# A change to a kernel

A Trainium2 kernel in raw Bass. Each change is traced through the code before it is run; then its result is given, and at the end why.

## The inputs

The reference program's inputs, by name, type and shape:

~~~text
L0_attn_hidden_states: float32 [8, 256, 128]
L0_attn_Wq: float32 [128, 128]
L0_attn_Wk: float32 [128, 128]
L0_attn_Wv: float32 [128, 128]
L0_attn_Wb: float32 [4, 128]
L0_attn_qconv_w: float32 [128, 4]
L0_attn_kconv_w: float32 [128, 4]
L0_attn_vconv_w: float32 [128, 4]
L0_attn_fir_short_w: float32 [4, 32, 3]
L0_attn_fir_long_w: float32 [4, 32, 63]
L0_attn_gate_w1: float32 [256, 160]
L0_attn_gate_b1: float32 [256]
L0_attn_gate_w2: float32 [16, 256]
L0_attn_log_temp: float32 [4]
L0_attn_base_bias: float32 [4, 4]
L0_attn_floor_raw: float32 [4, 4]
L0_attn_onorm_w: float32 [32]
L0_attn_Wo: float32 [128, 128]
L0_ffn_Wg: float32 [128, 8]
L0_ffn_W11: float32 [8, 128, 256]
L0_ffn_W12: float32 [8, 128, 256]
L0_ffn_W2: float32 [8, 256, 128]
~~~

## The kernel

This version passes the check below. Parts that the changes do not touch are left out, as marked.

~~~python
from contextlib import ExitStack
import concourse.bass as bass
from concourse import mybir
F32 = mybir.dt.float32
F32R = mybir.dt.float32r
ALU = mybir.AluOpType
ACT = mybir.ActivationFunctionType
AX = mybir.AxisListType
P = 128
B, L, D = 8, 256, 128
H, DH = 4, 32
C = 32
NPAIR = B // 2
TOK = 2 * L
NT = TOK // P
M = TOK // C
NC = L // C
HB = C // 2
KS, KL = 3, 63
LAGS = 3
NP = 4
HID = 256
E, FF = 8, 256
FC = FF // P
A1_VEC, A2_VEC, MIX_VEC, A1_POOL, B_VEC = 6, 22, 5, 28, 16
ONES_READY, PADS_READY, ALL_CONSTS = 1, 7, 33
WARM = 18
FIR_FIRST = 20
def gv(*halves):
    return [(what, i) for i in halves for what in ("gate", "sig", "value", "fuse")]
def y(e):
    return [("y", e), ("add", e)]
def dgv(i):
    return [(what, i) for what in ("dgate", "dsig", "dvalue")]
START = [("t16t", 0), ("conv", 0), ("mix0", 1), ("t16", 0), ("y_out", 0), *dgv(10), ("mix1", 1), ("dfuse", 10),
# ... lines 36 to 39 left out
SCAN = [[("ln_cen", 1), ("ln_sq", 1), ("dy", 6), *dgv(14), ("dadd", 6), ("ln_var", 1), ("conv", 3)],
# ... lines 41 to 50 left out
TAIL = [("delta", 0), ("fuse", 6), ("centre", 2), ("spread", 1), ("square", 2), ("y", 1), ("gate", 7), ("sig", 7),
        ("value", 7), ("hidden_x", 0), ("spread", 2), ("fuse", 7), ("stats", 0), ("gate", 8), ("sig", 8),
        ("gelu_set", 0), ("hidden_s", 0), ("add", 1), ("value", 8), ("y", 2), ("gelu", 0), ("exp_set", 0), ("fuse", 8),
        ("logits", 0), ("add", 2), ("y", 3), ("gate", 9), ("exp_in", 0), ("exp", 0), ("sig", 9), ("value", 9),
        ("softmax", 0), ("fuse", 9), ("add", 3)]
rest = [("fir", channel) for channel in range(FIR_FIRST, DH)]
for items in SCAN[:-1]:
    if rest and not any(what == "g" for what, _ in items):
        items.append(rest.pop(0))
assert not rest
SCAN[6].append(("split", 0))
SCAN[9].append(("reload", 0))
SCAN[12].append(("split", 1))
LAST_TAIL = TAIL + [("mix0", 0), ("gate", 10), ("sig", 10), ("value", 10), ("mix1", 0), ("fuse", 10), ("gate", 11),
                    ("sig", 11), ("value", 11), ("mix2", 0), ("mix_sq", 0), ("y", 4), ("fuse", 11), ("gate", 12),
                    ("sig", 12), ("value", 12), ("scale0", 0), ("add", 4), ("fuse", 12), ("y", 5), ("gate", 13),
                    ("sig", 13), ("value", 13), ("add", 5), ("scale1", 0), ("fuse", 13)]
ALONE = [("out", 1), ("dgate", 14), ("dsig", 14), ("dvalue", 14), ("ln_cen", 1), ("ln_sq", 1), ("dy", 6),
         ("dfuse", 14), ("dgate", 15), ("dsig", 15), ("dvalue", 15), ("ln_var", 1), ("dadd", 6), ("dfuse", 15),
         ("ln_out", 1), ("x2t", 1), ("dy", 7), ("dadd", 7), ("dstore", 0), ("router", 1), ("weigh", 0), *gv(0, 1, 2, 3)]
for expert in range(E):
    ALONE += [*y(expert), *gv(*(i for i in (2 * expert + 4, 2 * expert + 5) if i < E * FC))]
PATHS = (0, 3, 1, 2)
def build(nc, x, early, taps_row, late, toep_in, w11, w12, w2, out):
    ctx = ExitStack()
    with ctx:
        def sb(name, *shape):
            return ctx.enter_context(nc.sbuf_tensor(name, [P, *shape], F32))
        def sem(name):
            return ctx.enter_context(nc.semaphore(name))
        def parts(room, *widths):
            at = 0
            for w in widths:
                yield room[:, at:at + w]
                at += w
# ... lines 86 to 112 left out
        before, after = sb("before", E, E), sb("after", E, E)
# ... lines 114 to 128 left out
        t16 = sb("t16", M, C)
        kn, q_t, attn_t = (taps_room[:, TOK * k:TOK * k + TOK].rearrange("p (m c) -> p m c", c=C) for k in range(3))
        vb = sb("vb", M, DH)
# ... lines 132 to 151 left out
        x2t, x2_hi, x2_lo = sb("x2t", TOK), sb("x2_hi", TOK), sb("x2_lo", TOK)
# ... lines 153 to 158 left out
        ps = [ctx.enter_context(nc.psum_tensor(f"ps{i}", [P, 512], F32)) for i in range(8)]
        GATE, VALUE, YB = (5, 0), (6, 1), 7
        FIR = (2, 3, 5, 6)
        a_d = nc.dram_tensor("a_d", [M, P, C], F32).ap()
        t_d = nc.dram_tensor("t_d", [M, P, C], F32).ap()
# ... lines 164 to 176 left out
        s_ready = [sem(f"s_ready{n}") for n in range(NC - 1)]
        def freed(eng, name, value):
            if value > 0:
                eng.wait_ge(s[name], value)
        def chained(eng, name, t, total):
            count = [0]
            def link(ins, n=1):
                count[0] += n
                ins.then_inc(s[name], 1)
                eng.wait_ge(s[name], t * total + count[0])
            def end():
                assert count[0] == total, (name, count[0])
            link.end = end
            return link
        def pipeline(body):
            for b in range(-1, NPAIR):
                of = [pair if 0 <= pair < NPAIR else None for pair in (b + 2, b + 1, b, b - 1)]
                body(*of)
# ... lines 195 to 197 left out
        def mixed(t, b, last):
            return t if not last else None if t is None else b
        PARTS = (slice(0, NT), slice(NT, 2 * B))
        @block.sync
        def _(sp):
            sp.dma_start(x_sb[:, 0:NT, :], x_d[:, 0:NT, :]).then_inc(s["x_first_loaded"], 16)
            sp.dma_start(early_sb[:, :], early).then_inc(s["early_loaded"], 16)
            sp.dma_start(taps_room[:, :], taps_row.partition_broadcast(P)).then_inc(s["early_loaded"], 16)
            sp.dma_start(late_sb[:, :], late).then_inc(s["late_loaded"], 16)
            sp.dma_start(x_sb[:, NT:2 * B, :], x_d[:, NT:2 * B, :]).then_inc(s["x_rest_loaded"], 16)
            sp.dma_start(toep_room[:, :], toep_in).then_inc(s["toep_loaded"], 16)
            sp.wait_ge(s["ln_ms"], 2)
            sp.dma_start(w2_sb[:], w2.rearrange("e (c p) d -> p (e c) d", p=P)).then_inc(s["expert_loaded"], 16)
            def first(u):
                sp.wait_ge(s["a_ready"], u + 1)
                sp.dma_start(a_d.rearrange("m p j -> p m j"), a_hc[:, :, :]).then_inc(s["a_stored"], 16)
                sp.wait_ge(s["a_stored"], u * 16 + 16)
                blocks = a_d.rearrange("m (h k i) j -> k (m h) i j", h=H, k=2)
                for k in range(2):
                    sp.dma_start(a_it[64 * k:64 * k + 64, :, :],
                                 blocks[k, :, :, HB * k:HB * k + HB]).then_inc(s["a_items"], 16)
                if u == 0:
                    sp.wait_ge(s["zeros_ready"], 1)
                    sp.dma_start(t_d.rearrange("m p j -> p m j"), t16[:, :, :]).then_inc(s["t_zeroed"], 16)
                    sp.wait_ge(s["t_zeroed"], 16)
                sp.wait_ge(s["t_items"], u + 1)
                tblocks = t_d.rearrange("m (h k i) j -> k (m h) i j", h=H, k=2)
                for k in range(2):
                    sp.dma_start(tblocks[k, :, :, HB * k:HB * k + HB],
                                 t_it[64 * k:64 * k + 64, :, :]).then_inc(s["t_stored"], 16)
                freed(sp, "y_done", u)
                freed(sp, "t16t_ready", u)
                sp.wait_ge(s["t_stored"], u * 32 + 32)
                sp.dma_start(t16[:, :, :], t_d.rearrange("m p j -> p m j")).then_inc(s["t16_loaded"], 16)
            first(0)
            sp.wait_ge(s["v_ready"], NPAIR)
            sp.wait_ge(s["short_ready"], NPAIR)
            sp.dma_start(raw, w11.rearrange("e d f -> d e f")).then_inc(s["raw_loaded"], 16)
            for u in range(1, NPAIR):
                first(u)
        @block.gpsimd
        def _(pool):
            count = [0]
            def link(ins):
                count[0] += 1
                ins.then_inc(s["pool_consts"], 1)
                pool.wait_ge(s["pool_consts"], count[0])
# ... lines 245 to 248 left out
            link(pool.affine_select(out=ident[:], in_=ones[:], compare_op=ALU.is_equal, fill=0.0, base=0,
                                    pattern=[[-1, P]], channel_multiplier=1))
            pool.memset(t16[:], 0.0).then_inc(s["zeros_ready"], 1)
            def ln_power(g):
                pool.wait_ge(s["ln_ms"], g + 1)
                part = PARTS[g]
                pool.tensor_tensor(st[:, 2, part], st[:, 1, part], mh[:, part], ALU.pow).then_inc(s["ln_rs"], 1)
# ... lines 256 to 277 left out
            def norms(u):
                pool.wait_ge(s["ms_ready"], u + 1)
                for a in (1, 0):
                    pool.tensor_tensor(rn[:, a, :], ss[:, a, :], mh[:, 0:M], ALU.pow).then_inc(s["rn_ready"], 1)
# ... lines 282 to 306 left out
            def mix_norm(t):
                pool.wait_ge(s["om_ready"], t + 1)
                pool.tensor_tensor(g1[:, :], gm[:, :], mh[:, 0:M], ALU.pow).then_inc(s["orn_ready"], 1)
# ... lines 310 to 321 left out
            first(0)
            pipeline(body)
        def two_banks(p, i):
            return p >= 2 or 4 <= i < (10, E * FC)[p]
        def bank_of(p, i):
            return i % 2 if two_banks(p, i) else 0
        def units_before(p, i):
            same = [p * E * FC + i - j for j in range(1, p * E * FC + i + 1)]
            same = [g for g in same if bank_of(*divmod(g, E * FC)) == bank_of(p, i)]
            return same[0] + 1 if same else 0
        def out_bank(p, e):
            return (YB, 2)[e % 2] if p == NPAIR - 1 else YB
        OUT_AFTER, X2T_AFTER = 6, 7
        @block.tensor
        def _(pe):
            def heads(bank, col, n, lhs, rhs, **kw):
                for h in range(H):
                    q = slice(C * h, C * h + C)
                    ins = pe.matmul(bank[q, col:col + n], lhs(q), rhs(q), skip_group_check=True, **kw)
                return ins
            def chunks(ms, bank, n, lhs, rhs):
                for m in ms:
                    ins = heads(bank(m), n * m % 512, n, lambda q: lhs(q, m), lambda q: rhs(q, m),
                                start=True, stop=True)
                return ins
            def held():
                pe.wait_ge(s["pool_consts"], PADS_READY)
# ... lines 349 to 352 left out
            def turn(i):
                pe.wait_ge(s["xn_ready"], min(i, 1) + 1)
                for j in range(NT):
                    ins = pe.transpose(ps[i][:, P * j:P * j + P], xn[:, NT * i + j, :], ident[:, :])
                ins.then_inc(s["xt_done"], 1)
            def project_v(i):
                pe.wait_ge(s["w_scaled"], 13)
                pe.wait_ge(s["xt_copied"], i + 1)
                for k in range(4):
                    ins = pe.matmul(ps[4 + i][:, :], wvc[:, k, :], xnp[:, 2 * i:2 * i + 2, k:k + L],
                                    start=(k == 0), stop=(k == 3))
                ins.then_inc(s["v_proj"], 1)
# ... lines 365 to 376 left out
            def project(u):
                for part in range(4):
                    conv(u, part)
            def project_beta(u):
                pe.wait_ge(s["w_scaled"], 9)
                pe.wait_ge(s["k_silu"], u + 1)
                pe.matmul(ps[1][:, :], wbe[:, :, :], xnp[:, bass.ds(u * 2, 2), KS:KS + L],
                          start=True, stop=True).then_inc(s["beta_done"], 1)
            def scores(u1, half):
                if half == 0:
                    held()
                    pe.wait_ge(s["kq_ready"], u1)
                    pe.wait_ge(s["q_silu"], u1)
                    pe.wait_ge(s["b_tanh"], u1)
                ins = chunks(range(8 * half, 8 * half + 8), lambda m: ps[m // 8], 64, lambda q, m: kq_t[q, 0, m, :],
                             lambda q, m: kq_t[q, :, m, :])
                ins.then_inc(s["g_done"], 1)
            def long_filter(c):
                for lag in range(LAGS):
                    ins = heads(ps[FIR[c // 8]], c % 8 * B * NC, B * NC,
                                lambda q: toep[q, c, C * lag:C * lag + C],
                                lambda q: v_hc[q, :, 2 - lag:2 - lag + NC, c],
                                start=(lag == 0), stop=(lag == LAGS - 1))
                if c % 8 == 7:
                    ins.then_inc(s["fir_done"], 1)
# ... lines 402 to 413 left out
            project_v(3)
            pe.wait_ge(s["v_ready"], NPAIR)
            pe.wait_ge(s["toep_loaded"], 16)
            for c in range(FIR_FIRST):
                long_filter(c)
            pe.wait_ge(s["long_ready"], 2)
            def expert_product(bank, high, low, i):
                cols = (slice(None), i // FC, slice(P * (i % FC), P * (i % FC) + P))
                for k, (a, c) in enumerate(((high, x2_hi), (low, x2_hi), (high, x2_lo))):
                    ins = pe.matmul(bank[:, :], a[cols].bitcast(F32R), c[:, :].bitcast(F32R), start=(k == 0), stop=(k == 2))
                return ins
            def body(u, t, b, c):
                u1 = None if u is None else u + 1
                (t1, t_16) = (None, None) if t is None else (t + 1, t * 16 + 16)
                def gate(i, p=b):
                    if p is None:
                        return
                    if i == 0:
                        pe.wait_ge(s["w_split"], 4)
                        pe.wait_ge(s["x2_split"], p * 2 + 2)
                    elif u is not None and two_banks(p, i) and not two_banks(p, i - 1):
                        pe.wait_ge(s["attn_ready"], u + 1)
                    freed(pe, "sg_ready", units_before(p, i))
                    expert_product(ps[GATE[bank_of(p, i)]], w11_sb, w11_lo, i).then_inc(s["gate_done"], 1)
                def value(i, p=b):
                    if p is None:
                        return
                    freed(pe, "fu_ready", units_before(p, i))
                    expert_product(ps[VALUE[bank_of(p, i)]], w12_sb, w12_lo, i).then_inc(s["val_done"], 1)
                def down(e, p=b):
                    if p is None:
                        return
                    pe.wait_ge(s["fu_ready"], p * E * FC + FC * e + FC)
                    yb = ps[out_bank(p, e)]
                    if e == 0:
                        pe.wait_ge(s["r_in"], p + 1)
                    if e == OUT_AFTER and p < NPAIR - 1:
                        pe.wait_ge(s["x1_ready"], p + 2)
                    if e == X2T_AFTER and p < NPAIR - 1:
                        pe.wait_ge(s["x2t_ready"], p + 2)
                    freed(pe, "acc_done", p * E + e - (p == NPAIR - 1 and e > 0))
                    for j in range(NT):
                        for f in range(FC):
                            ins = pe.matmul(yb[:, P * j:P * j + P], fu[:, e % 2, f, P * j:P * j + P],
                                            w2_sb[:, FC * e + f, :], start=(f == 0), stop=(f == FC - 1))
                    ins.then_inc(s["y2_done"], 1)
                def later(step):
                    return lambda i: step(i, c)
                def g_half(half):
                    if u is not None:
                        scores(u1, half)
                def fir(c):
                    if b is None:
                        long_filter(c)
                def hidden_x(_):
                    if t is not None:
                        pe.wait_ge(s["delta_ready"], t + 1)
                        for k in range(2):
                            pe.matmul(ps[2 + k][:, :], w1x[:, P * k:P * k + P], xnp[:, bass.ds(t * 2, 2), KS:KS + L],
                                      start=True, stop=False)
                def hidden_s(_):
                    if t is not None:
                        pe.wait_ge(s["stats_ready"], t + 1)
                        for k in range(2):
                            pe.matmul(ps[2 + k][:, :], w1s[:, P * k:P * k + P],
                                      stats_t[:, :, :].rearrange("p m t -> p (m t)"),
                                      start=False, stop=True).then_inc(s["hmid_done"], 1)
                def logits(_):
                    if t is not None:
                        pe.wait_ge(s["hm_ready"], t * 2 + 2)
                        for k in range(2):
                            ins = pe.matmul(ps[4][:, :], w2e[:, k, :, :].rearrange("p h j -> p (h j)"), hm[:, k, :],
                                            start=(k == 0), stop=(k == 1))
                        ins.then_inc(s["lg_done"], 1)
                def output(_):
                    if b is not None:
                        if c is not None:
                            pe.wait_ge(s["acc_done"], c * E + OUT_AFTER)
                        pe.wait_ge(s["ot_ready"], b + 1)
                        for j in range(NT):
                            ins = pe.matmul(ps[YB][:, P * j:P * j + P], o_t[:, P * j:P * j + P], wo_sb,
                                            start=True, stop=True)
                        ins.then_inc(s["wo_done"], 1)
                def project_qk(part):
                    if u is not None:
                        conv(u, part)
                def beta_out(_):
                    if u is not None:
                        project_beta(u)
                def t16_off(_):
                    if t is not None:
                        held()
                        freed(pe, "ex_in", t)
                        pe.wait_ge(s["aoff_ready"], t1)
                        pe.wait_ge(s["t16_loaded"], t_16)
                        chunks(range(M), lambda m: ps[4], 32, lambda q, m: a_off_t[q, m, :],
                               lambda q, m: t16[q, m, :]).then_inc(s["y_done"], 1)
                def t32(_):
                    if t is not None:
                        held()
                        pe.wait_ge(s["y_ready"], t1)
                        pe.wait_ge(s["t16t_ready"], t1)
                        chunks(range(M), lambda m: ps[2], 32, lambda q, m: y_sb[q, m, :],
                               lambda q, m: t16_t[q, m, :]).then_inc(s["t32_done"], 1)
                def w(_):
                    if t is not None:
                        held()
                        pe.wait_ge(s["t32_ready"], t1)
                        pe.wait_ge(s["kb_ready"], t1)
                        chunks(range(M), lambda m: ps[3], 32, lambda q, m: kb[q, m, :],
                               lambda q, m: t32_t[q, m, :]).then_inc(s["w_done"], 1)
                def x2t_turn(_):
                    if b is not None:
                        pe.wait_ge(s["xn2_ready"], b + 1)
                        if c is not None:
                            pe.wait_ge(s["acc_done"], c * E + X2T_AFTER)
                        for j in range(NT):
                            ins = pe.transpose(ps[YB][:, P * j:P * j + P], cen2[:, j, :], ident[:, :])
                        ins.then_inc(s["x2t_done"], 1)
                def router(_):
                    if b is not None:
                        pe.wait_ge(s["expert_loaded"], 16)
                        pe.wait_ge(s["x2t_ready"], b + 1)
                        freed(pe, "acc_done", b * E)
                        for j in range(NT):
                            ins = pe.matmul(ps[YB][:, E * j:E * j + E], x2t[:, P * j:P * j + P], wg_sb,
                                            start=True, stop=True)
                        ins.then_inc(s["r_done"], 1)
                steps = {"gate": gate, "value": value, "y": down, "g": g_half, "fir": fir, "hidden_x": hidden_x,
                         "hidden_s": hidden_s, "logits": logits, "out": output, "conv": project_qk, "beta": beta_out,
                         "t16": t16_off, "t32": t32, "w": w, "x2t": x2t_turn, "router": router,
                         "dgate": later(gate), "dvalue": later(value), "dy": later(down)}
                def run(items):
                    for what, i in items:
                        if what in steps:
                            steps[what](i)
                if t is None:
                    return run(ALONE)
                run(START)
                for n in range(NC):
                    if t is not None:
                        held()
                        if n == 0:
                            pe.wait_ge(s["w_ready"], t1)
                            pe.wait_ge(s["vb_ready"], t1)
                            pe.wait_ge(s["moved"], t1)
                        else:
                            pe.wait_ge(s_ready[n - 1], t1)
                        for k in range(2):
                            m = k * NC + n
                            ins = heads(ps[4], DH * k, DH, lambda q: t32_t[q, m, :], lambda q: vb[q, m, :],
                                        start=True, stop=(n == 0))
                            if n:
                                ins = heads(ps[4], DH * k, DH, lambda q: wneg_t[q, m, :], lambda q: s_sb[q, k, :],
                                            start=False, stop=True)
                        ins.then_inc(s["u_done"], 1)
                    run(SCAN[2 * n])
                    if t is not None:
                        held()
                        pe.wait_ge(u_ready[n], t1)
                        if n < NC - 1:
                            for k in range(2):
                                m = k * NC + n
                                ins = heads(ps[3], DH * k, DH, lambda q: kn[q, m, :], lambda q: u_sb[q, k, :],
                                            start=(n == 0 and k == 0), stop=(n == NC - 2))
                            ins.then_inc(s["s_done"], 1)
                        for k in range(2):
                            m = k * NC + n
                            if n:
                                heads(ps[2], DH * m, DH, lambda q: q_t[q, m, :], lambda q: s_sb[q, k, :],
                                      start=True, stop=False)
                            ins = heads(ps[2], DH * m, DH, lambda q: attn_t[q, m, :], lambda q: u_sb[q, k, :],
                                        start=(n == 0), stop=True)
                        ins.then_inc(s["o_done"], 1)
                    run(SCAN[2 * n + 1])
                run(TAIL if u is not None else LAST_TAIL)
            pipeline(body)
        @block.scalar
        def _(act):
            half = "p (b l) -> p b l"
            def turn(i):
                act.wait_ge(s["xt_done"], i + 1)
                act.activation(xnp[:, 2 * i:2 * i + 2, KS:KS + L], ps[i][:, :].rearrange(half, b=2),
                               ACT.Copy).then_inc(s["xt_copied"], 1)
            act.wait_ge(s["pool_consts"], PADS_READY)
            for g in range(2):
                act.wait_ge(s["ln_cen"], g + 1)
                act.activation(xsq[:, PARTS[g], :], xn[:, PARTS[g], :], ACT.Square).then_inc(s["ln_sq"], 1)
                if g == 0:
                    turn(0)
            def project_v(i):
                act.wait_ge(s["v_proj"], i + 1)
                if i >= 2:
                    act.wait_ge(s["v_ready"], i - 1)
                    act.wait_ge(s["short_ready"], i - 1)
                act.activation(vf[i % 2][:, :, 2:2 + L], ps[4 + i][:, :].rearrange(half, b=2),
                               ACT.Silu).then_inc(s["v_silu"], 1)
                act.wait_ge(s["v_silu"], i + 1)
                act.activation(sf[i % 2], vf[i % 2][:, :, 0:L], ACT.Copy,
                               scale=fs_sb[:, 0:1]).then_inc(s["short_first"], 1)
            bank = "p (m t) -> p m t"
            def k_silu(u):
                act.wait_ge(s["k_done"], u + 1)
                act.activation(kf[:, :, :], ps[1][:, :].rearrange(bank, m=M), ACT.Silu).then_inc(s["k_silu"], 1)
            def q_silu(u):
                act.wait_ge(s["q_done"], u + 1)
                act.activation(qf[:, :, :], ps[0][:, :].rearrange(bank, m=M), ACT.Silu).then_inc(s["q_silu"], 1)
            def qk_squares(u):
                act.wait_ge(s["qk_ready"], u * 2 + 2)
                act.activation(qk_sq[:, :, :, :], qk_hc[:, :, :, :], ACT.Square).then_inc(s["qk_squared"], 1)
            def project(u):
                k_silu(u)
                q_silu(u)
                qk_squares(u)
            def project_beta(u):
                act.wait_ge(s["beta_done"], u + 1)
                act.activation(tb[:, :, :], ps[1][:, :].rearrange(bank, m=M), ACT.Tanh, scale=0.5).then_inc(s["b_tanh"], 1)
# ... lines 631 to 644 left out
            def long_out(c):
                act.wait_ge(s["fir_done"], c + 1)
                act.activation(long_hc[:, :, 8 * c:8 * c + 8].rearrange("p m c -> p c m"),
                               ps[FIR[c]][:, :].rearrange("p (c m) -> p c m", c=8), ACT.Copy).then_inc(s["long_ready"], 1)
            for c in range(FIR_FIRST // 8):
                long_out(c)
            def body(u, t, b, c):
                def gate(i, p=b):
                    if p is None:
                        return
                    act.wait_ge(s["gate_done"], p * E * FC + i + 1)
                    freed(act, "fu_ready", p * E * FC + i - 1)
                    act.activation(sg[:, i % 2, :], ps[GATE[bank_of(p, i)]][:, :], ACT.Silu).then_inc(s["sg_ready"], 1)
                def reload(_):
                    if b is None:
                        act.wait_ge(s["w_split"], 2)
                        act.dma_start(raw, w12.rearrange("e d f -> d e f")).then_inc(s["raw_loaded"], 16)
                def fir(c):
                    if b is None and c % 8 == 7:
                        long_out(c // 8)
                def delta(_):
                    if t is not None:
                        act.wait_ge(s["o_done"], t * NC + NC)
                        act.activation(delta_hc[:, :, :], ps[2][:, :].rearrange("p (m d) -> p m d", m=M),
                                       ACT.Copy).then_inc(s["delta_ready"], 1)
                def square(p):
                    if t is not None:
                        act.wait_ge(s["cen_ready"], t * NP + PATHS.index(p) + 1)
                        act.activation(psq[:, p, :, :], pcen[:, p, :, :], ACT.Square).then_inc(s["psq_ready"], 1)
                def hidden(_):
                    if t is not None:
                        for k in range(2):
                            act.wait_ge(s["hmid_done"], t * 2 + k + 1)
                            act.activation(hm[:, k, :], ps[2 + k][:, :], ACT.Gelu,
                                           bias=b1_sb[:, k:k + 1]).then_inc(s["hm_ready"], 1)
                def table(k, function):
                    def step(_):
                        if t is not None:
                            act.activation(table_out[:, 2 * t + k:2 * t + k + 1], ones[:, 0:1], function)
                    return step
                def exp_in(_):
                    if t is not None:
                        act.wait_ge(s["ex_in"], t + 1)
                        act.activation(pr[:, :, :], lb[:, :, :], ACT.Exp, scale=temp[:, 1:2]).then_inc(s["ex_out"], 1)
                def mix_sq(last):
                    pair = mixed(t, b, last)
                    if pair is not None:
                        act.wait_ge(s["mix_ready"], pair + 1)
                        act.activation(psq[:, 0, :, :], oh[:, :, :], ACT.Square).then_inc(s["osq_ready"], 1)
                def moved(_):
                    if t is not None:
                        act.wait_ge(s["attn_ready"], t + 1)
                        act.activation(kn[:, :, :], kn_next[:, :, :], ACT.Copy)
                        act.activation(q_t[:, :, :], kq_t[:, 1, :, :], ACT.Copy)
                        act.activation(attn_t[:, :, :], attn_next[:, :, :], ACT.Copy).then_inc(s["moved"], 1)
                def beside(step):
                    return lambda _: step(u) if u is not None else None
                def tanh(_):
                    if u is not None:
                        project_beta(u)
                def y_out(_):
                    if t is not None:
                        act.wait_ge(s["y_done"], t + 1)
                        act.activation(y_sb[:, :, :], ps[4][:, :].rearrange(bank, m=M), ACT.Copy).then_inc(s["y_ready"], 1)
                def w_out(_):
                    if t is not None:
                        act.wait_ge(s["w_done"], t + 1)
                        act.activation(wneg_t[:, :, :], ps[3][:, :].rearrange(bank, m=M), ACT.Copy,
                                       scale=-1.0).then_inc(s["w_ready"], 1)
                def ln_sq(_):
                    if b is not None:
                        act.wait_ge(s["b_cen"], b + 1)
                        act.activation(sq2[:, :, :], cen2[:, :, :], ACT.Square).then_inc(s["b_sq"], 1)
                def x2t_out(_):
                    if b is not None:
                        act.wait_ge(s["x2t_done"], b + 1)
                        act.activation(x2t[:, :], ps[YB][:, :], ACT.Copy).then_inc(s["x2t_ready"], 1)
                def router(_):
                    if b is not None:
                        act.wait_ge(s["r_in"], b + 1)
                        act.activation(rt[:, :, :], rs[:, :, :], ACT.Exp).then_inc(s["r_ex"], 1)
                steps = {"reload": reload, "sig": gate, "fir": fir, "delta": delta, "square": square, "gelu": hidden, "exp": exp_in, "gelu_set": table(0, ACT.Gelu), "exp_set": table(1, ACT.Exp),
# ... lines 727 to 729 left out
                         "dstore": lambda _: store(c)}
                def run(items):
                    for what, i in items:
                        if what in steps:
                            steps[what](i)
                def store(p):
                    if p is not None:
                        act.wait_ge(s["acc_done"], p * E + E)
                        act.dma_start(out_d[:, bass.ds(p * NT, NT), :], x1_two[p % 2][:, :, :]).then_inc(s["out_stored"], 16)
                if t is None:
                    run(ALONE)
                    return store(b)
                run(START)
                for n in range(NC):
                    if t is not None:
                        act.wait_ge(s["u_done"], t * NC + n + 1)
                        if n:
                            act.wait_ge(s["o_done"], t * NC + n)
                        act.activation(u_sb[:, :, :], ps[4][:, 0:2 * DH].rearrange("p (b d) -> p b d", b=2),
                                       ACT.Copy).then_inc(u_ready[n], 1)
                    run(SCAN[2 * n])
                    if t is not None and n < NC - 1:
                        act.wait_ge(s["s_done"], t * (NC - 1) + n + 1)
                        if n:
                            act.wait_ge(s["o_done"], t * NC + n + 1)
                        act.activation(s_sb[:, :, :], ps[3][:, 0:2 * DH].rearrange("p (b d) -> p b d", b=2),
                                       ACT.Copy).then_inc(s_ready[n], 1)
                    run(SCAN[2 * n + 1])
                run(TAIL if u is not None else LAST_TAIL)
            pipeline(body)
            act.wait_ge(s["out_stored"], 16 * NPAIR)
        @block.vector
        def _(dve):
            def flat(a):
                return a.rearrange("p m c -> p (m c)")
            def scaled(dst, src, k):
                for j in range(4):
                    dve.tensor_tensor(dst[:, j, :], src, taps[:, k, j, :], ALU.mult).then_inc(s["w_scaled"], 1)
            norm = chained(dve, "v_vec", 0, 4 + 2 * NPAIR)
            def centre(g):
                part = PARTS[g]
                xt = x_sb[:, part, :]
                dve.wait_ge(s[("x_first_loaded", "x_rest_loaded")[g]], 16)
                norm(dve.tensor_reduce(st[:, 0, part], xt, AX.X, ALU.add))
                dve.scalar_tensor_tensor(xn[:, part, :], st[:, 0, part].unsqueeze(2).to_broadcast([P, part.stop - part.start, D]),
                                         -1.0 / D, xt, ALU.mult, ALU.add).then_inc(s["ln_cen"], 1)
            def variance(g):
                v = st[:, 1, PARTS[g]]
                dve.wait_ge(s["ln_sq"], g + 1)
                norm(dve.tensor_reduce(v, xsq[:, PARTS[g], :], AX.X, ALU.add))
                dve.tensor_scalar(v, v, 1.0 / D, 1e-5, ALU.mult, ALU.add).then_inc(s["ln_ms"], 1)
            def normal(g):
                part = PARTS[g]
                rows = xn[:, part, :]
                dve.wait_ge(s["ln_rs"], g + 1)
                dve.tensor_tensor(rows, rows, st[:, 2, part].unsqueeze(2).to_broadcast([P, part.stop - part.start, D]),
                                  ALU.mult).then_inc(s["xn_ready"], 1)
# ... lines 787 to 797 left out
            def project_v(i):
                v = vf[i % 2]
                dve.wait_ge(s["v_silu"], i + 1)
                for b in range(2):
                    ins = dve.transpose(v_hc[:, 2 * i + b, 2:2 + NC, :].rearrange("p n c -> p (n c)"), v[:, b, 2:2 + L])
                ins.then_inc(s["v_ready"], 1)
            def short_v(i):
                v, f = vf[i % 2], sf[i % 2]
                dve.wait_ge(s["short_first"], i + 1)
                norm(dve.scalar_tensor_tensor(f, v[:, :, 1:1 + L], fs_sb[:, 1:2], f, ALU.mult, ALU.add))
                norm(dve.scalar_tensor_tensor(f, v[:, :, 2:2 + L], fs_sb[:, 2:3], f, ALU.mult, ALU.add))
                dve.transpose(short_hc[:, M * i:M * i + M, :].rearrange("p m d -> p (m d)"),
                              f.rearrange("p b l -> p (b l)")).then_inc(s["short_ready"], 1)
            def k_hc(u):
                dve.wait_ge(s["k_silu"], u + 1)
                dve.transpose(flat(qk_hc[:, 1, :, :]), flat(kf[:, :, :])).then_inc(s["qk_ready"], 1)
            def q_hc(u):
                dve.wait_ge(s["q_silu"], u + 1)
                dve.transpose(flat(qk_hc[:, 0, :, :]), flat(qf[:, :, :])).then_inc(s["qk_ready"], 1)
            def norms(u, chain):
                dve.wait_ge(s["qk_squared"], u + 1)
                chain(dve.tensor_reduce(ss[:, :, :], qk_sq[:, :, :, :], AX.X, ALU.add))
                dve.tensor_scalar(ss[:, :, :], ss[:, :, :], 1e-6, None, ALU.add).then_inc(s["ms_ready"], 1)
            def to_beta(u, chain):
                dve.wait_ge(s["b_tanh"], u + 1)
                freed(dve, "vb_ready", u)
                chain(dve.transpose(flat(beta[:, :, :]), flat(tb[:, :, :])))
                dve.tensor_scalar(beta[:, :, :], beta[:, :, :], 0.5, 0.5, ALU.mult, ALU.add).then_inc(s["beta_ready"], 1)
# ... lines 826 to 905 left out
            def body(u, t, b, c):
# ... lines 907 to 945 left out
                def value(i, p=b):
                    if p is None:
                        return
                    e, f = i // FC, i % FC
                    dve.wait_ge(s["sg_ready"], p * E * FC + i + 1)
                    dve.wait_ge(s["val_done"], p * E * FC + i + 1)
                    freed(dve, "y2_done", p * E + e - 1)
                    dve.tensor_tensor(fu[:, e % 2, f, :], sg[:, i % 2, :], ps[VALUE[bank_of(p, i)]][:, :],
                                      ALU.mult).then_inc(s["fu_ready"], 1)
# ... lines 955 to 964 left out
                def norm(_):
                    if u is not None:
                        normalise(u, first)
                def masked(_):
                    if u is not None:
                        masks(u, first)
                def path(p, pair):
                    if p == 2:
                        return delta_hc[:, :, :].rearrange("p (b n) d -> p b n d", b=2)
                    if p == 3:
                        return v_hc[:, bass.ds(pair * 2, 2), 2:2 + NC, :]
                    return (short_hc, long_hc)[p][:, bass.ds(pair * M, M), :].rearrange("p (b n) d -> p b n d", b=2)
                def by_batch(a):
                    return a.rearrange("p (b n) d -> p b n d", b=2)
                def centre(p):
# ... lines 980 to 989 left out
                    dve.tensor_scalar(stats[:, :, 2 * p], pmean[:, p, :], 1.0 / DH, None, ALU.mult)
                def spread(p):
                    if t is None:
                        return
                    dve.wait_ge(s["psq_ready"], t * NP + PATHS.index(p) + 1)
                    chain(dve.tensor_reduce(pvar[:, p, :], psq[:, p, :, :], AX.X, ALU.add))
                    chain(dve.tensor_scalar(stats[:, :, 2 * p + 1], pvar[:, p, :], 1.0 / DH, None, ALU.mult))
                def stats_out(_):
                    if t is not None:
                        dve.transpose(flat(stats_t[:, :, :]), flat(stats[:, :, :])).then_inc(s["stats_ready"], 1)
# ... lines 1000 to 1039 left out
                def mean_square(last):
                    pair = mixed(t, b, last)
                    if pair is not None:
                        dve.wait_ge(s["osq_ready"], pair + 1)
                        chain_m[last](dve.tensor_reduce(gm[:, :], psq[:, 0, :, :], AX.X, ALU.add))
                        dve.tensor_scalar(gm[:, :], gm[:, :], 1.0 / DH, 1e-5, ALU.mult, ALU.add).then_inc(s["om_ready"], 1)
                def scale(last):
                    pair = mixed(t, b, last)
                    if pair is not None:
                        dve.wait_ge(s["orn_ready"], pair + 1)
                        chain_m[last](dve.tensor_tensor(oh[:, :, :], oh[:, :, :],
                                                          g1[:, :].unsqueeze(2).to_broadcast([P, M, DH]), ALU.mult))
                        dve.transpose(o_t[:, :], flat(oh[:, :, :])).then_inc(s["ot_ready"], 1)
                        chain_m[last].end()
                def output(_):
                    if b is not None:
                        dve.wait_ge(s["wo_done"], b + 1)
                        freed(dve, "out_stored", b * 16 - 16)
                        dve.tensor_tensor(x1_two[b % 2][:, :, :], ps[YB][:, :].rearrange("p (j d) -> p j d", j=NT),
                                          x_sb[:, bass.ds(b * NT, NT), :], ALU.add).then_inc(s["x1_ready"], 1)
                def t16t(_):
                    if t is not None:
                        dve.wait_ge(s["t16_loaded"], t * 16 + 16)
                        dve.transpose(flat(t16_t[:, :, :]), flat(t16[:, :, :])).then_inc(s["t16t_ready"], 1)
                def v_beta(_):
                    if t is not None:
                        dve.tensor_tensor(vb[:, :, :].rearrange("p (b n) d -> p b (n d)", b=2),
                                          v_hc[:, bass.ds(t * 2, 2), 2:2 + NC, :].rearrange("p b n d -> p b (n d)"),
                                          beta[:, :, :].rearrange("p (b n) d -> p b (n d)", b=2),
                                          ALU.mult).then_inc(s["vb_ready"], 1)
                def t32_add(_):
                    if t is not None:
                        dve.wait_ge(s["t16t_ready"], t + 1)
                        dve.wait_ge(s["t32_done"], t + 1)
                        dve.tensor_tensor(t32_t[:, :, :], ps[2][:, :].rearrange("p (m t) -> p m t", m=M), t16_t[:, :, :],
                                          ALU.add).then_inc(s["t32_ready"], 1)
                def beside(step, *more):
                    return lambda _: step(u, *more) if u is not None else None
                def beta_hc(_):
                    if u is not None:
                        to_beta(u, first)
                def ln_cen(_):
                    if b is not None:
                        dve.wait_ge(s["x1_ready"], b + 1)
                        x1 = x1_two[b % 2]
                        chain_b(dve.tensor_reduce(st2[:, 0, :], x1[:, :, :], AX.X, ALU.add))
                        dve.scalar_tensor_tensor(cen2[:, :, :], st2[:, 0, :].unsqueeze(2).to_broadcast([P, NT, D]), -1.0 / D,
                                                 x1[:, :, :], ALU.mult, ALU.add).then_inc(s["b_cen"], 1)
                def ln_var(_):
                    if b is not None:
                        dve.wait_ge(s["b_sq"], b + 1)
                        chain_b(dve.tensor_reduce(st2[:, 1, :], sq2[:, :, :], AX.X, ALU.add))
                        dve.tensor_scalar(st2[:, 1, :], st2[:, 1, :], 1.0 / D, 1e-5, ALU.mult, ALU.add).then_inc(s["b_ms"], 1)
                def ln_out(_):
                    if b is not None:
                        dve.wait_ge(s["b_rs"], b + 1)
                        dve.tensor_tensor(cen2[:, :, :], cen2[:, :, :], st2[:, 2, :].unsqueeze(2).to_broadcast([P, NT, D]),
                                          ALU.mult).then_inc(s["xn2_ready"], 1)
                def x2_parts(_):
                    if b is not None:
                        dve.wait_ge(s["x2t_ready"], b + 1)
                        freed(dve, "val_done", b * E * FC)
                        dve.tensor_copy(x2_hi[:, :].bitcast(F32R), x2t[:, :]).then_inc(s["x2_split"], 1)
                        dve.wait_ge(s["x2_split"], b * 2 + 1)
                        dve.tensor_tensor(x2_lo[:, :].bitcast(F32R), x2t[:, :], x2_hi[:, :],
                                          ALU.subtract).then_inc(s["x2_split"], 1)
                def router(_):
                    if b is not None:
                        dve.wait_ge(s["r_done"], b + 1)
                        chain_b(dve.tensor_reduce(st2[:, 3, :], ps[YB][:, 0:NT * E].rearrange("p (j e) -> p j e", e=E),
                                                  AX.X, ALU.max))
                        dve.tensor_tensor(rs[:, :, :], ps[YB][:, 0:NT * E].rearrange("p (j e) -> p j e", e=E),
                                          st2[:, 3, :].unsqueeze(2).to_broadcast([P, NT, E]),
                                          ALU.subtract).then_inc(s["r_in"], 1)
                def parts_of(k):
                    if b is None:
                        high, low = ((w11_sb, w11_lo), (w12_sb, w12_lo))[k]
                        dve.wait_ge(s["raw_loaded"], 16 * k + 16)
                        dve.tensor_copy(high[:, :, :].bitcast(F32R), raw).then_inc(s["w_split"], 1)
                        dve.wait_ge(s["w_split"], 2 * k + 1)
                        dve.tensor_tensor(low[:, :, :].bitcast(F32R), raw, high[:, :, :],
                                          ALU.subtract).then_inc(s["w_split"], 1)
                steps = {"split": parts_of, "fuse": value, "add": down, "norm": norm, "mask": masked, "weigh": weigh, "centre": centre,
                         "spread": spread, "stats": stats_out, "exp_in": exp_in, "softmax": softmax, "mix0": mix(0),
                         "mix1": mix(1), "mix2": mix(2), "scale0": mean_square, "scale1": scale, "out": output,
                         "t16t": t16t, "vb": v_beta, "t32_add": t32_add, "k_hc": beside(k_hc), "q_hc": beside(q_hc),
                         "norms": beside(norms, first if u is not None else None), "beta_hc": beta_hc, "ln_cen": ln_cen,
                         "ln_var": ln_var, "ln_out": ln_out, "x2t": x2_parts, "router": router,
                         "dfuse": lambda i: value(i, c), "dadd": lambda e: down(e, c)}
                def run(items):
                    for what, i in items:
                        steps.get(what, lambda _: None)(i)
                if t is None:
                    return run(ALONE)
                run(START)
                for items in SCAN:
                    run(items)
                run(TAIL if u is not None else LAST_TAIL)
            pipeline(body)
_OUT = (B, L, D)
def kernel(**inputs):
    import numpy as np
    import concourse.bacc as bacc
    from concourse.bass_utils import run_bass_kernel_spmd
    a = {k.split("_", 2)[2]: np.asarray(v) for k, v in inputs.items()}
    def heads(v):
        return np.repeat(v.reshape(H, -1), C, axis=0)
    w1 = a["gate_w1"].T
# ... lines 1148 to 1150 left out
    late = np.concatenate([a["Wq"].T, a["Wk"].T, a["Wo"].T, w1[:D], w1s, a["gate_b1"].reshape(2, P).T,
                           a["gate_w2"].T.reshape(2, P, H * NP).transpose(1, 0, 2).reshape(P, 2 * H * NP), a["Wg"],
                           heads(a["base_bias"]), heads(a["floor_raw"]), heads(a["log_temp"]),
                           np.tile(a["onorm_w"], H).reshape(P, 1)], axis=1)
# ... lines 1155 to 1162 left out
    for name, v in laid:
        v = np.ascontiguousarray(v)
        arrays[f"in_{name}"] = v
        args.append(nc.dram_tensor(f"in_{name}", v.shape, mybir.dt.from_np(v.dtype), kind="ExternalInput").ap())
    args.append(nc.dram_tensor("out_y", _OUT, F32, kind="ExternalOutput").ap())
# ... lines 1168 to 1171 left out
~~~

## The check

Each version is built for the chip and then run in the instruction-level simulator with its race detector on. The run must end, and the outputs must be finite and agree with the reference within bounds. A version can fail by a data race, a semaphore race, a deadlock, NaN or inf, wrong values, a read of memory that it has not written, or a refusal by the build. The simulator fills memory that was never written with NaN and refuses most reads of bytes that still belong to an earlier tile.

## Change 1, to the kernel above

~~~diff
--- before.py
+++ after.py
@@ -61,13 +61,26 @@
 SCAN[6].append(("split", 0))
 SCAN[9].append(("reload", 0))
 SCAN[12].append(("split", 1))
-LAST_TAIL = TAIL + [("mix0", 0), ("gate", 10), ("sig", 10), ("value", 10), ("mix1", 0), ("fuse", 10), ("gate", 11),
-                    ("sig", 11), ("value", 11), ("mix2", 0), ("mix_sq", 0), ("y", 4), ("fuse", 11), ("gate", 12),
-                    ("sig", 12), ("value", 12), ("scale0", 0), ("add", 4), ("fuse", 12), ("y", 5), ("gate", 13),
-                    ("sig", 13), ("value", 13), ("add", 5), ("scale1", 0), ("fuse", 13)]
-ALONE = [("out", 1), ("dgate", 14), ("dsig", 14), ("dvalue", 14), ("ln_cen", 1), ("ln_sq", 1), ("dy", 6),
-         ("dfuse", 14), ("dgate", 15), ("dsig", 15), ("dvalue", 15), ("ln_var", 1), ("dadd", 6), ("dfuse", 15),
-         ("ln_out", 1), ("x2t", 1), ("dy", 7), ("dadd", 7), ("dstore", 0), ("router", 1), ("weigh", 0), *gv(0, 1, 2, 3)]
+LAST_START = [("t16t", 0), ("moved", 0), ("t16", 0), ("y_out", 0), ("mix0", 1), *dgv(10), ("mix1", 1), ("dfuse", 10),
+              ("t32", 0), ("t32_add", 0), ("dy", 4), ("mix2", 1), ("mix_sq", 1), ("vb", 0), *dgv(11), ("w", 0), ("w_out", 0),
+              ("dfuse", 11), ("scale0", 1)]
+LAST_SCAN = [[*dgv(12), ("dadd", 4)], [("dfuse", 12), ("dy", 5), ("scale1", 1)], [*dgv(13)], [("out", 1), ("dadd", 5)],
+             [("ln_cen", 1), ("ln_sq", 1), ("dfuse", 13), *dgv(14)], [("ln_var", 1), ("dfuse", 14)],
+             [("dy", 6), *dgv(15)], [("ln_out", 1), ("dadd", 6), ("dfuse", 15)], [("x2t", 1), ("dy", 7), ("centre", 0)],
+             [("dadd", 7), ("router", 1), ("square", 0), ("dstore", 0)], gv(0), [("centre", 3), *gv(1)],
+             [("spread", 0), ("square", 3), ("weigh", 0)], [("gate", 2), ("sig", 2)],
+             [("value", 2), ("fuse", 2), ("spread", 3)], [("gate", 3), ("centre", 1), ("sig", 3), ("value", 3), ("square", 1)]]
+def moved_up(items, units, experts):
+    back = {"gate": units, "sig": units, "value": units, "fuse": units, "y": experts, "add": experts}
+    return [(what, i - back.get(what, 0)) for what, i in items]
+LAST_TAIL = moved_up(TAIL, 3, 1) + [
+    ("mix0", 0), *gv(7), ("mix1", 0), ("gate", 8), ("sig", 8), ("value", 8), ("mix2", 0), ("mix_sq", 0), ("y", 3),
+    ("fuse", 8), ("gate", 9), ("sig", 9), ("value", 9), ("scale0", 0), ("add", 3), ("fuse", 9), ("gate", 10), ("sig", 10),
+    ("value", 10), ("y", 4), ("fuse", 10), ("gate", 11), ("sig", 11), ("value", 11), ("scale1", 0), ("fuse", 11), ("add", 4)]
+ALONE = [("out", 1), *dgv(12), ("dfuse", 12), ("ln_cen", 1), ("ln_sq", 1), ("dy", 5), *dgv(13), ("ln_var", 1),
+         ("dfuse", 13), ("dadd", 5), *dgv(14), ("ln_out", 1), ("dfuse", 14), *dgv(15), ("x2t", 1), ("dy", 6),
+         ("dfuse", 15), ("dadd", 6), ("gate", 0), ("sig", 0), ("dy", 7), ("value", 0), ("dadd", 7), ("dstore", 0),
+         ("router", 1), ("fuse", 0), ("gate", 1), ("sig", 1), ("value", 1), ("weigh", 0), ("fuse", 1), *gv(2, 3)]
 for expert in range(E):
     ALONE += [*y(expert), *gv(*(i for i in (2 * expert + 4, 2 * expert + 5) if i < E * FC))]
 PATHS = (0, 3, 1, 2)
@@ -331,7 +344,7 @@
             return same[0] + 1 if same else 0
         def out_bank(p, e):
             return (YB, 2)[e % 2] if p == NPAIR - 1 else YB
-        OUT_AFTER, X2T_AFTER = 6, 7
+        OUT_AFTER, X2T_AFTER = (6, 6, 5, None), (7, 7, 6, None)
         @block.tensor
         def _(pe):
             def heads(bank, col, n, lhs, rhs, **kw):
@@ -447,9 +460,9 @@
                     yb = ps[out_bank(p, e)]
                     if e == 0:
                         pe.wait_ge(s["r_in"], p + 1)
-                    if e == OUT_AFTER and p < NPAIR - 1:
+                    if e == OUT_AFTER[p]:
                         pe.wait_ge(s["x1_ready"], p + 2)
-                    if e == X2T_AFTER and p < NPAIR - 1:
+                    if e == X2T_AFTER[p]:
                         pe.wait_ge(s["x2t_ready"], p + 2)
                     freed(pe, "acc_done", p * E + e - (p == NPAIR - 1 and e > 0))
                     for j in range(NT):
@@ -488,7 +501,7 @@
                 def output(_):
                     if b is not None:
                         if c is not None:
-                            pe.wait_ge(s["acc_done"], c * E + OUT_AFTER)
+                            pe.wait_ge(s["acc_done"], c * E + OUT_AFTER[c])
                         pe.wait_ge(s["ot_ready"], b + 1)
                         for j in range(NT):
                             ins = pe.matmul(ps[YB][:, P * j:P * j + P], o_t[:, P * j:P * j + P], wo_sb,
@@ -526,7 +539,7 @@
                     if b is not None:
                         pe.wait_ge(s["xn2_ready"], b + 1)
                         if c is not None:
-                            pe.wait_ge(s["acc_done"], c * E + X2T_AFTER)
+                            pe.wait_ge(s["acc_done"], c * E + X2T_AFTER[c])
                         for j in range(NT):
                             ins = pe.transpose(ps[YB][:, P * j:P * j + P], cen2[:, j, :], ident[:, :])
                         ins.then_inc(s["x2t_done"], 1)
@@ -549,7 +562,8 @@
                             steps[what](i)
                 if t is None:
                     return run(ALONE)
-                run(START)
+                run(START if u is not None else LAST_START)
+                scan = SCAN if u is not None else LAST_SCAN
                 for n in range(NC):
                     if t is not None:
                         held()
@@ -567,7 +581,7 @@
                                 ins = heads(ps[4], DH * k, DH, lambda q: wneg_t[q, m, :], lambda q: s_sb[q, k, :],
                                             start=False, stop=True)
                         ins.then_inc(s["u_done"], 1)
-                    run(SCAN[2 * n])
+                    run(scan[2 * n])
                     if t is not None:
                         held()
                         pe.wait_ge(u_ready[n], t1)
@@ -585,7 +599,7 @@
                             ins = heads(ps[2], DH * m, DH, lambda q: attn_t[q, m, :], lambda q: u_sb[q, k, :],
                                         start=(n == 0), stop=True)
                         ins.then_inc(s["o_done"], 1)
-                    run(SCAN[2 * n + 1])
+                    run(scan[2 * n + 1])
                 run(TAIL if u is not None else LAST_TAIL)
             pipeline(body)
         @block.scalar
@@ -739,7 +753,8 @@
                 if t is None:
                     run(ALONE)
                     return store(b)
-                run(START)
+                run(START if u is not None else LAST_START)
+                scan = SCAN if u is not None else LAST_SCAN
                 for n in range(NC):
                     if t is not None:
                         act.wait_ge(s["u_done"], t * NC + n + 1)
@@ -747,14 +762,14 @@
                             act.wait_ge(s["o_done"], t * NC + n)
                         act.activation(u_sb[:, :, :], ps[4][:, 0:2 * DH].rearrange("p (b d) -> p b d", b=2),
                                        ACT.Copy).then_inc(u_ready[n], 1)
-                    run(SCAN[2 * n])
+                    run(scan[2 * n])
                     if t is not None and n < NC - 1:
                         act.wait_ge(s["s_done"], t * (NC - 1) + n + 1)
                         if n:
                             act.wait_ge(s["o_done"], t * NC + n + 1)
                         act.activation(s_sb[:, :, :], ps[3][:, 0:2 * DH].rearrange("p (b d) -> p b d", b=2),
                                        ACT.Copy).then_inc(s_ready[n], 1)
-                    run(SCAN[2 * n + 1])
+                    run(scan[2 * n + 1])
                 run(TAIL if u is not None else LAST_TAIL)
             pipeline(body)
             act.wait_ge(s["out_stored"], 16 * NPAIR)
@@ -1131,8 +1146,8 @@
                         steps.get(what, lambda _: None)(i)
                 if t is None:
                     return run(ALONE)
-                run(START)
-                for items in SCAN:
+                run(START if u is not None else LAST_START)
+                for items in (SCAN if u is not None else LAST_SCAN):
                     run(items)
                 run(TAIL if u is not None else LAST_TAIL)
             pipeline(body)
~~~

### Trace

1. Hunks in order.
 - Hunk 1 adds `LAST_START`, `LAST_SCAN` and `moved_up`, and rewrites `LAST_TAIL` and `ALONE`. It moves expert units, `y`/`add`, `out`, layernorm and centre steps between slots. Banks touched: 0, 1, 5, 6, 7 and the scan's 2, 3, 4.
 - Hunks 2 to 5 make `OUT_AFTER` `(6, 6, 5, None)` and `X2T_AFTER` `(7, 7, 6, None)`, indexed by pair, for waits on `x1_ready`, `x2t_ready` and `acc_done` around bank `YB` = 7.
 - The remaining hunks choose the LAST lists on PE, ACT and DVE when `u is None`. No buffer or shape changes.

2. Which bodies change. `pipeline` gives (u,t,b,c) = (1,0,None,None), (2,1,0,None), (3,2,1,0), (None,3,2,1), (None,None,3,2). The first three still use `START`, `SCAN` and `TAIL`. The fourth uses `LAST_START`, `LAST_SCAN` and `LAST_TAIL`. The fifth uses `ALONE`.

3. List length and unit coverage. `LAST_SCAN` holds 16 lists, and `scan[2 * n + 1]` reaches 15. For c=1, body 3 ended its `TAIL` with unit 9 and add 3. Body 4 then runs units 10 to 15 and `dy`/`dadd` 4 to 7. For b=2 it runs units 0 to 3, then the shifted tail gives 4 to 6 with experts 0 to 2, then units 7 to 11 with experts 3 and 4. `ALONE` takes units 12 to 15 and experts 5 to 7. Every unit and expert appears once, in ascending order.

4. Do units share a slot too early? Gate (3,0) in `ALONE` is the nearest case. `units_before(3,0)`: the last bank-0 unit is global 46, so `sg_ready` ≥ 47, given by sig 14. `x2_split` ≥ 8 comes from DVE `x2t`, which needs `val_done` ≥ 48, and PE has issued `dgv(15)` before its `x2t`. Value 15 needs `fu_ready` ≥ 46, given by `dfuse` 13. ACT's sig 0 needs `fu_ready` ≥ 47, given by `dfuse` 14. This closes.

5. Path statistics. `PATHS` = (0,3,1,2). The centre order is 0, 3, 1, then 2 in the tail, and the square order is the same. `spread` 0 sits in list 12 after `square` 0 in list 9; `spread` 3 in list 14 follows `square` 3 in list 12. `square` 0 overwrites `psq[:,0]` after DVE's `scale0` read it, because it waits on `cen_ready`, incremented later on DVE. This closes with the printed waits; the hidden part of `centre` is not judged.

6. Start of the last scan. PE needs `w_ready`, `vb_ready` and `moved`. `LAST_START` lists `moved`, `t16`, `y_out`, `t32`, `t32_add`, `vb`, `w`, `w_out`, each producer ahead of its consumer. The ACT dictionary lines carrying some of these keys are left out, so their spelling is not judged.

7. Waits around `YB` in `ALONE` (b=3, c=2). PE `output` waits `acc_done` ≥ 2*8 + 5 = 21. Pair 2's adds 0 to 4 are complete by the end of `LAST_TAIL`, which makes 16 + 5 = 21. `dy` 5 then waits `x1_ready` ≥ 4, and DVE runs `out` first. PE `x2t` waits 22, given by `dadd` 5, which stands before `ln_out` and `x2t`. `dy` 6 waits `x2t_ready` ≥ 4. The new constants for pair 2 match the new list.

8. The same test for body 4 (b=2, c=1). PE executes `pe.wait_ge(s["acc_done"], c * E + OUT_AFTER[c])` = 8 + 6 = 14. How many adds precede `out`? Pair 0 gave 8. Body 3's tail brings pair 1 through add 3, giving 12. `("dadd", 4)` in list 0 gives 13. List 3 is `[("out", 1), ("dadd", 5)]`, with `out` ahead of `dadd` 5.

9. Is `acc_done` really one per add? The increment lies in the left-out part of DVE's `down`, but printed waits fix the count: `freed(pe, "acc_done", p * E + e - ...)` before down e, the router's `b * E`, and `store`'s `p * E + E`. The old `ALONE` agrees: it began with `out` after `LAST_TAIL` ended at add 5, with `OUT_AFTER` = 6. Value 14 therefore needs `dadd` 5 of pair 1.

10. Can DVE reach `dadd` 5? It runs list 3 in order. `output` first executes `dve.wait_ge(s["wo_done"], b + 1)`, value 3. `wo_done` is incremented only by PE's `output`, once per pair, so it stands at 2 after pairs 0 and 1. PE's third increment follows its wait for 14, and DVE's 14th add follows its wait for 3. The cycle is: PE waits `acc_done` 14, DVE waits `wo_done` 3.

11. Can another engine break it? `dadd` maps to DVE's `down` only; in PE and ACT that key has no visible entry, and PE's `dy` 5 in list 1 adds only to `y2_done`. The semaphores are monotonic here, so timing does not help. ACT eventually stops too, at `ln_sq` or a scan wait whose PE producer is stuck. The Trainium skill's hang page names an unsatisfiable set of semaphore waits as a usual cause.

12. `X2T_AFTER[1]` = 7 for the same body: `x2t` in list 8 waits 8 + 7 = 15, and `dadd` 6 is in list 7, so that one would hold. `dy` 6 in list 6 waits `x1_ready` ≥ 3, which DVE's `out` in list 3 would give if it finished. Only the `OUT_AFTER` entry for pair 1 disagrees with its list.

13. Weighing. Units, banks and path order close on the printed lines. The PE/DVE cycle in `LAST_SCAN[3]` is met on every schedule, before any output of pair 2 exists. No unordered access was found ahead of it. The forecast is a deadlock.

Verdict before the run: it deadlocks (chance of passing: 3 in 100).

### Result

The version deadlocked.

~~~text
DeadlockException: Deadlock detected!
simulate(): machine quiescent with 8 timeline(s) still parked — deadlock:
  Core 0: DVE waits for PE, PE waits for DVE.
  Core 0: DVE is stuck at I-5723 (EventSemaphore, just before kernel.py:1073): wo_done (Sem181) is 2 and must be >= 3. PE I-3512 (Matmult, kernel.py:507) would add 1, but comes 4 instructions after I-3508, where PE is stuck; 1 more instruction would add to it.
  Core 0: PE is stuck at I-3508 (EventSemaphore, just before kernel.py:507): acc_done (Sem201) is 13 and must be >= 14. DVE I-5730 (TensorScalarPtr, kernel.py:977) would add 1, but comes 6 instructions after I-5723, where DVE is stuck; 18 more instructions would add to it.
  Core 0: SP is stuck at I-6180 (EventSemaphore, just after kernel.py:244): barrier_Pool_Activation_PE_DVE_SP_release (Sem97) is 0 and must be >= 1. PL I-6183 (EventSemaphore) would add 4, but comes 6 instructions after I-405, where PL is stuck.
  Core 0: ACT is stuck at I-4690 (EventSemaphore, just before kernel.py:763): u_done (Sem162) is 26 and must be >= 27. PE I-3530 (Matmult, kernel.py:353) would add 1, but comes 21 instructions after I-3508, where PE is stuck; 5 more instructions would add to it.
  Core 0: PL is stuck at I-405 (TensorTensor, kernel.py:328): b_ms (Sem185) is 2 and must be >= 3. DVE I-5742 (TensorScalarPtr, kernel.py:1107) would add 1, but comes 12 instructions after I-5723, where DVE is stuck; 1 more instruction would add to it.
~~~

## Trying a fix

Steps 8 to 10 found it: DVE holds `wo_done` at 2, needing 3, while PE holds `acc_done` at 13, needing 14. `LAST_SCAN[3]` must run `dadd` 5 first. Lowering `OUT_AFTER[1]` to 5 would instead park `dy` 5, in list 1, ahead of `out`.

~~~diff
--- before.py
+++ after.py
@@ -65,5 +65,5 @@
               ("t32", 0), ("t32_add", 0), ("dy", 4), ("mix2", 1), ("mix_sq", 1), ("vb", 0), *dgv(11), ("w", 0), ("w_out", 0),
               ("dfuse", 11), ("scale0", 1)]
-LAST_SCAN = [[*dgv(12), ("dadd", 4)], [("dfuse", 12), ("dy", 5), ("scale1", 1)], [*dgv(13)], [("out", 1), ("dadd", 5)],
+LAST_SCAN = [[*dgv(12), ("dadd", 4)], [("dfuse", 12), ("dy", 5), ("scale1", 1)], [*dgv(13)], [("dadd", 5), ("out", 1)],
              [("ln_cen", 1), ("ln_sq", 1), ("dfuse", 13), *dgv(14)], [("ln_var", 1), ("dfuse", 14)],
              [("dy", 6), *dgv(15)], [("ln_out", 1), ("dadd", 6), ("dfuse", 15)], [("x2t", 1), ("dy", 7), ("centre", 0)],
~~~

`dadd` 5 needs only `dy` 5, which PE issues in list 1, so `acc_done` reaches 14 before DVE waits for `wo_done`. `dy` 6 follows `out`, and the printed waits through `x2t`, `router` and `ALONE` close for pairs 1 and 2. No count or buffer changes. The risk is a second fault in the left-out Pool order, `weigh` or `centre` lines that the deadlock hid; the printed lines suggest none. Chance of passing: 87 in 100.

The patched version passed the check.

The run confirms that the swap in `LAST_SCAN[3]` cures the cycle, and the check finds no second fault behind it; the patched version was not run on a chip. It adds no order beyond what PE's wait already demands and gives up none of the change. "`dadd` 5 needs only `dy` 5" rests on the left-out part of DVE's `down`.

## Why change 1 failed

The rule comes from the code: a wait must not sit ahead, in a queue, of the only work that lets another engine meet it. Before the change, the fourth body, where the changed version stuck, ran `START` and `SCAN`, and its `out` stands in lines left out. The printed match is in the body after it: `LAST_TAIL` ended at add 5 before `ALONE` began with `out`, as `OUT_AFTER` = 6 asks. PE's wait for those adds protects bank `YB`, and the patched version keeps it. A chip would hang as well, since these are real semaphore waits; the Trainium skill's hang page lists unsatisfiable waits as a cause.

The trace in hindsight. The trace's forecast was right, and by the real cause. Step 8 decided it by counting the adds, and step 10 closed the cycle; both hold. Step 9 rested on the left-out part of DVE's `down` for one increment per add, and I-5730 now settles that it adds 1 to `acc_done`. Step 11 left ACT's stop open between two places; it is the scan wait `u_done` ≥ 27, at n=2 of t=3. Steps 5 and 6 left parts of `centre` and the ACT dictionary unjudged; the patched version keeps those items and passes, which settles that they hold for the check.

To carry over. When a work list that several engines share is reordered, or a wait constant such as `OUT_AFTER` changes, count for each stage the increments that the producer issues before the waiting item. Where they fall short of the wait, check that the producer does not wait on the consumer before it gives the rest.
